# A change to a kernel

A Trainium2 kernel in raw Bass. Each change is traced through the code before it is run; then its result is given, and at the end why.

## The inputs

From the reference program:

~~~python
kernel_name = 'mk_gnn_preln_d1_gnn_r8_f166b4'
_drawn_inputs = setup_inputs
def setup_inputs(seed: int=0):
    np.random.seed(seed)
    _w = jnp.asarray
    def _rec_inputs():
        import jax
        import jax.numpy as jnp
        _gk = jax.random.key(seed)
        x = -0.000202 + 1 * jax.random.normal(jax.random.fold_in(_gk, 1), (12500, 64), jnp.float32)
        src = jax.random.randint(jax.random.fold_in(_gk, 2), (400000,), 0, 12500, jnp.int32)
        dst = jnp.minimum((12500 * jax.random.uniform(jax.random.fold_in(_gk, 3), (400000,)) ** 2.0).astype(jnp.int32), 99999)
        _o = jnp.argsort(dst, stable=True)
        src = src[_o]
        dst = dst[_o]
        edge_attr_16 = 0.000283511 + 1.00007 * jax.random.normal(jax.random.fold_in(_gk, 11), (400000, 16), jnp.float32)
        return (x, src, dst, edge_attr_16)
    x, src, dst, edge_attr_16 = _rec_inputs()
    def _L0_gnn_setup():
        import jax, jax.numpy as jnp
        import numpy as np
        N_NODES = 12500
        N_EDGES = 150000
        HIDDEN = 64
        EDGE_DIM = 16
        LN_EPS = 1e-06
        key = jax.random.key(seed)
        ks = jax.random.split(key, 10)
        node_features = jax.random.normal(ks[0], (N_NODES, HIDDEN), dtype=jnp.float32)
        edge_index = jax.random.randint(ks[1], (2, N_EDGES), 0, N_NODES, dtype=jnp.int64)
        edge_features = jax.random.normal(ks[2], (N_EDGES, EDGE_DIM), dtype=jnp.float32)
        s1 = 1.0 / np.sqrt(HIDDEN + EDGE_DIM)
        W1 = jax.random.normal(ks[3], (HIDDEN + EDGE_DIM, HIDDEN), dtype=jnp.float32) * s1
        b1 = jnp.zeros((HIDDEN,), dtype=jnp.float32)
        s2 = 1.0 / np.sqrt(HIDDEN)
        W2 = jax.random.normal(ks[4], (HIDDEN, HIDDEN), dtype=jnp.float32) * s2
        b2 = jnp.zeros((HIDDEN,), dtype=jnp.float32)
        s3 = 1.0 / np.sqrt(2 * HIDDEN)
        W3 = jax.random.normal(ks[5], (2 * HIDDEN, HIDDEN), dtype=jnp.float32) * s3
        b3 = jnp.zeros((HIDDEN,), dtype=jnp.float32)
        ln_scale = jnp.ones((HIDDEN,), dtype=jnp.float32)
        ln_bias = jnp.zeros((HIDDEN,), dtype=jnp.float32)
        return {'node_features': node_features, 'edge_features': edge_features, 'edge_index': edge_index, 'W1': W1, 'b1': b1, 'W2': W2, 'b2': b2, 'W3': W3, 'b3': b3, 'ln_scale': ln_scale, 'ln_bias': ln_bias}
    _L0_gnn_all = _L0_gnn_setup()
    _L0_gnn_in = {k: v for k, v in _L0_gnn_all.items() if k in ('W1', 'b1', 'W2', 'b2', 'W3', 'b3', 'ln_scale', 'ln_bias')}
    del _L0_gnn_all
    return {'x': x, 'src': src, 'dst': dst, 'edge_attr_16': edge_attr_16, 'L0_gnn_W1': _L0_gnn_in['W1'], 'L0_gnn_b1': _L0_gnn_in['b1'], 'L0_gnn_W2': _L0_gnn_in['W2'], 'L0_gnn_b2': _L0_gnn_in['b2'], 'L0_gnn_W3': _L0_gnn_in['W3'], 'L0_gnn_b3': _L0_gnn_in['b3'], 'L0_gnn_ln_scale': _L0_gnn_in['ln_scale'], 'L0_gnn_ln_bias': _L0_gnn_in['ln_bias']}
def setup_inputs(seed=0):
    import zlib
    import numpy as np
    out = dict(_drawn_inputs(seed))
    spreads = {'L0_gnn_b1': (0.0, 0.1),
     'L0_gnn_b2': (0.0, 0.1),
     'L0_gnn_b3': (0.0, 0.773),
     'L0_gnn_ln_scale': (1.0, 0.2),
     'L0_gnn_ln_bias': (0.0, 0.1)}
    factors = {}
    for name, (base, spread) in spreads.items():
        noise = np.random.default_rng([zlib.crc32(name.encode()), seed]).standard_normal(out[name].shape)
        drawn = base * np.exp(spread * noise) if base else spread * noise
        out[name] = jnp.asarray(drawn.astype(out[name].dtype))
    for name, factor in factors.items():
        out[name] = (out[name] * factor).astype(out[name].dtype)
    return out
~~~

## The kernel

This version passes the check below. Parts that the changes do not touch are left out, as marked.

~~~python
from contextlib import ExitStack
import concourse.bass as bass
from concourse import mybir
F32 = mybir.dt.float32
I32 = mybir.dt.int32
BF16 = mybir.dt.bfloat16
ALU = mybir.AluOpType
ACT = mybir.ActivationFunctionType
AX = mybir.AxisListType
P = 128
T = 5
SLOTS = 5
RAW = 10
W = 64
NP = 125
MAIN_P = 120
# ... lines 17 to 23 stand in the diff
HALVES = [(0, 7), (7, 13)]
TURN = 2
LN1_EPS = 1e-5
LN2_EPS = 1e-6
def gnn_layer(nc, x, src_t, side_t, side_row, dst_t, edge_t, side_edge_t, w1, b1, w2_t, b2, w3, b3, ln_scale, ln_bias, out):
    N, H = x.shape
    MAINS, KE, _ = edge_t.shape
    SIDES = side_edge_t.shape[0]
    NCH = MAINS + SIDES
# ... lines 33 to 35 left out
    STEPS = 2 * SLOTS
    SUPER = STEPS + 1
    DENSE = SIDES - RAW
    S = DENSE - 1
# ... lines 40 to 43 left out
    FINAL = NCH - 1
# ... lines 45 to 47 left out
    NJ = N // NP
    BJ = 2 * PAIRS
    NB = NJ // BJ
    FJ = UNIT * UNITS
    FB = NJ // FJ
# ... lines 53 to 58 left out
    q_dram = nc.dram_tensor("q_dram", (NP, NJ * H), F32, kind="Internal").ap()
# ... lines 60 to 65 left out
    out_v = out.rearrange("(p j) h -> p (j h)", p=NP)
    parts = [(0, MAIN_P), (MAIN_P, NP)]
    with ExitStack() as ctx:
        def sb(name, shape, dt=F32):
            return ctx.enter_context(nc.sbuf_tensor(name, shape, dt))
        def sem(name):
            return ctx.enter_context(nc.semaphore(name))
        region = sb("region", [P, 2 * NJ * H])
        xr = region[0:NP, 0:NJ * H]
        hq = region[:, NJ * H:2 * NJ * H]
        LANES = A1 * PIECES * G * H // 2
        lanes = region[:, 0:LANES].bitcast(BF16).rearrange("p (a c n) -> p a c n", a=A1, c=PIECES)
        at = LANES
        lane_hot = []
        for lo, hi in HALVES:
# ... lines 81 to 87 left out
        h_blk = sb("h_blk", [P, 2, BJ * H])
        hT = sb("hT", [P, 2, PAIRS, NP])
        raw_hT = sb("raw_hT", [P, (T + 1) // 2, P])
        sq = sb("sq", [NP, FJ * H])
        mean = sb("mean", [NP, NJ])
        total = sb("total", [NP, NJ])
        var = sb("var", [NP, NJ])
        std = sb("std", [NP, NJ])
        rstd = sb("rstd", [NP, NJ])
        w_edge = sb("w_edge", [KE + 1, T * H])
        w1_pair = sb("w1_pair", [P, 2 * H])
        w3_pair = sb("w3_pair", [P, 2 * H])
        w3a = sb("w3a", [2 * H, H])
# ... lines 101 to 107 stand in the diff
        scale_row = sb("scale_row", [NP, H])
        bias_row = sb("bias_row", [NP, H])
        eps = sb("eps", [P, 2])
        ident = sb("ident", [P, P])
        iota = sb("iota", [P, W])
# ... lines 113 to 116 left out
        rel = dst_all[:].bitcast(F32)
# ... lines 118 to 120 left out
        raw = sb("raw", [P, RAW * T * H])
# ... lines 122 to 126 left out
        msg = sb("msg", [P, 3, T, H + 1])
        hot = sb("hot", [P, T, W])
        sums_all = sb("sums_all", [P, N + W])
        sums = sums_all[0:H + 1, :]
# ... lines 131 to 141 left out
        first_tab = sb("first_tab", [1, NCH + 1], I32)
        low = sb("low", [P, T], I32)
        mask = sb("mask", [P, T, G])
# ... lines 145 to 157 stand in the diff
            return psum[:, b * BANK:(b + n) * BANK]
        ps_hT = [bank(2 * s, 2).rearrange("p (i n) -> p i n", n=P) for s in range(2)]
        ps_out = [bank(4 + 2 * s, 2) for s in range(2)]
        ps_base = bank(2, 2)
        ps_lo = bank(4, 2).rearrange("p (i n) -> p i n", n=P)
        ps_hi = bank(6, 2).rearrange("p (i n) -> p i n", n=P)
        ps_edge = [bank(0), bank(1), bank(2)]
        ps_seg = bank(3)
        ps_iota, ps_lane_key, ps_width = bank(4)[:, 0:W], bank(4)[:, W:W + A1], bank(4)[:, W + A1:W + A1 + 1]
        ps_q = bank(5, 2)
# ... lines 168 to 174 stand in the diff
        table_stored, r_stored, q_stored = sem("table_stored"), sem("r_stored"), sem("q_stored")
        hT_saved = [sem(f"hT_saved{s}") for s in range(2)]
        pad_zero, pad_stored = sem("pad_zero"), sem("pad_stored")
        q_back, last_q_back = sem("q_back"), sem("last_q_back")
        stage_landed, high_ready, rest_ready, middle_ready, lane_ready = (
            sem("stage_landed"), sem("high_ready"), sem("rest_ready"), sem("middle_ready"), sem("lane_ready"))
        key_landed = [sem(f"key_landed{s}") for s in range(2)]
        key_ready = [sem(f"key_ready{s}") for s in range(2)]
        low_ready, mask_ready = sem("low_ready"), sem("mask_ready")
        lane_hot_ready, burst_done, picked_ready, dense_ready, dense_z_ready = (
            sem("lane_hot_ready"), sem("burst_done"), sem("picked_ready"), sem("dense_ready"), sem("dense_z_ready"))
        edge_landed = [sem(f"edge_landed{s}") for s in range(MIX)]
        rows_landed = [sem(f"rows_landed{s}") for s in range(SLOTS)]
        ranges_landed, out_stored = sem("ranges_landed"), sem("out_stored")
        filled, consts, w_step, w_scaled = sem("filled"), sem("consts"), sem("w_step"), sem("w_scaled")
        summed, averaged, centred, squared, var_ready, std_ready, rstd_ready = (
            sem("summed"), sem("averaged"), sem("centred"), sem("squared"), sem("var_ready"), sem("std_ready"),
            sem("rstd_ready"))
        h_ready, r_ready = sem("h_ready"), sem("r_ready")
        turned, turned_copied, node_out, t_copied = (
            sem("turned"), sem("turned_copied"), sem("node_out"), sem("t_copied"))
        hT_back, q_out, q_ready = sem("hT_back"), sem("q_out"), sem("q_ready")
        wagg_ready, wagg_copied, tables_copied = sem("wagg_ready"), sem("wagg_copied"), sem("tables_copied")
        ends_ready, ends_turned, range_step, base_spread, tables_ready = (
            sem("ends_ready"), sem("ends_turned"), sem("range_step"), sem("base_spread"), sem("tables_ready"))
        idx_ready, u_ready, z_ready, msg_ready = sem("idx_ready"), sem("u_ready"), sem("z_ready"), sem("msg_ready")
        sums_zero = sem("sums_zero")
        hot_ready, rel_moved, seg_ready, sums_added, sums_whole = (
            sem("hot_ready"), sem("rel_moved"), sem("seg_ready"), sem("sums_added"), sem("sums_whole"))
        raw_summed, raw_averaged, raw_centred, raw_squared, raw_var_ready, raw_std_ready, raw_rstd_ready = (
            sem("raw_summed"), sem("raw_averaged"), sem("raw_centred"), sem("raw_squared"), sem("raw_var_ready"),
# ... lines 206 to 215 stand in the diff
                   (w_edge[KE:KE + 1, :].rearrange("a (t h) -> a t h", t=T),
                    b1.rearrange("(a t h) -> a t h", a=1, t=1).broadcast_to([1, T, H]))]
        for t in range(T):
            weights.append((w_edge[t * D:(t + 1) * D, t * H:(t + 1) * H], w1[H:H + D, :]))
        for tile, vec in ((b3_row, b3), (scale_row, ln_scale), (bias_row, ln_bias)):
            weights.append((tile[:], vec.rearrange("(a h) -> a h", a=1).broadcast_to([NP, H])))
        W_LANDED = 16 * len(weights)
        def block_cols(b):
            return bass.ds(b * (BJ * H), BJ * H)
        def saved_cols(b):
# ... lines 226 to 231 stand in the diff
            return vec.rearrange("p (j a) -> p j a", a=1).broadcast_to([parts_n, n, H])
        def over_j(row, n):
            return row.rearrange("p (a h) -> p a h", a=1).broadcast_to([NP, n, H])
        def by_node(cols):
            return cols.rearrange("p (j h) -> p j h", h=H)
        squares_at = (sq[:], h_blk[0:NP].rearrange("p s n -> p (s n)"))
# ... lines 238 to 247 left out
        def super_place(p):
            return 2 if p == SUPER - 1 else p % 2
# ... lines 250 to 252 left out
        KEY_PARTS = [(0, (T - 1) * P), ((T - 1) * P, T * P)]
# ... lines 254 to 261 left out
        def _(sp):
# ... lines 263 to 289 left out
            for lo, hi in parts:
                sp.dma_start(out_v[lo:hi, :], xr[lo:hi, :]).then_inc(r_stored, 16)
# ... lines 292 to 304 left out
            def load_key(b, part):
                lo, hi = KEY_PARTS[part]
                sp.dma_start(key[:, lo:hi],
                             side_row[bass.ds(b, 1), lo:hi].broadcast_to([P, hi - lo])).then_inc(key_landed[part], 16)
            def next_key(b, d):
                if d in (2 * T - 3, STEPS - 1):
                    sp.wait_ge(lane_hot_ready, b * STEPS + d + 1)
# ... lines 312 to 318 stand in the diff
                    if k == 2:
                        sp.wait_ge(q_ready, i + 1)
                        for lo, hi in parts:
                            sp.dma_start(q_dram[lo:hi, block_cols(i)], q_blk[lo:hi, :]).then_inc(q_stored, 16)
# ... lines 323 to 350 left out
            sp.wait_ge(raw_turned, RAW)
            for j in range(PRE):
                n = SLOTS * RAW + j
# ... lines 354 to 360 stand in the diff
                    d = step_at(p)
                    if d is None:
                        refill_side(s + RAW, super_chunk(s, p))
# ... lines 364 to 366 left out
                    if not last:
                        next_key(s + 1, d)
            with sp.Fori(0, S - 1) as s:
# ... lines 370 to 376 stand in the diff
            nc.gpsimd.memset(w_edge[:], 0.0).then_inc(filled, 1)
            nc.gpsimd.memset(w1_pair[:], 0.0).then_inc(filled, 1)
            nc.gpsimd.memset(eps[:, 0:1], LN1_EPS).then_inc(filled, 1)
# ... lines 380 to 382 left out
            nc.gpsimd.memset(ident[:], 0.0).then_inc(consts, 1)
            pool.wait_ge(consts, 1)
            nc.gpsimd.affine_select(out=ident[:], in_=ident[:], compare_op=ALU.not_equal, fill=1.0, base=0,
                                    pattern=[[-1, P]], channel_multiplier=1).then_inc(consts, 1)
            nc.gpsimd.iota(iota[:], pattern=[[1, W]], base=0, channel_multiplier=0,
                           allow_small_or_imprecise_dtypes=True).then_inc(consts, 1)
            nc.gpsimd.memset(ones[:], 1.0).then_inc(consts, 1)
            nc.gpsimd.memset(zero_row, 0.0).then_inc(consts, 1)
# ... lines 391 to 396 stand in the diff
            for r in range(RAW):
                for t in range(T):
                    tile = r * T + t
                    nc.gpsimd.indirect_dma_start(
                        out=raw[:, (r * T + t) * H:(r * T + t + 1) * H], out_offset=None, in_=x,
                        in_offset=bass.IndirectOffsetOnAxis(ap=side_all[:, tile:tile + 1], axis=0),
                    ).then_inc(raw_landed, 16)
            pool.wait_ge(table_stored, 16 * 2 * NB)
            def gather(n, k):
                pool.wait_ge(idx_ready, n + 1)
                pool.nop(nofuse=True)
                for t in range(T):
                    nc.gpsimd.indirect_dma_start(
                        out=rows[:, k, t * H:(t + 1) * H], out_offset=None, in_=table[0:N, :],
                        in_offset=bass.IndirectOffsetOnAxis(ap=idx[:, k, t:t + 1], axis=0),
                    ).then_inc(rows_landed[k], 16)
            with pool.Fori(0, MAINS // SLOTS) as i:
                for k in range(SLOTS):
# ... lines 415 to 425 stand in the diff
                act.wait_ge(centred, g + 1)
                if g >= 2:
                    act.wait_ge(var_ready, g - 1)
                nc.scalar.activation(squares_at[g % 2], hq[0:NP, final_cols(g)], ACT.Square).then_inc(squared, 1)
            act.wait_ge(var_ready, FB)
            act.wait_ge(filled, 5)
            nc.scalar.activation(std[:], var[:], ACT.Sqrt, bias=eps[0:NP, 0:1], scale=1.0 / H).then_inc(std_ready, 1)
            def copy_turned(i, s, first):
# ... lines 434 to 437 left out
                nc.scalar.copy(hT[:, s, :, :], ps_hT[s][:, 0:PAIRS, 0:NP]).then_inc(turned_copied, 1)
            def copy_products(i, s):
                act.wait_ge(node_out, 2 * i + s + 1)
                nc.scalar.copy(t_all[:, block_cols(2 * i + s)], ps_out[s][0:NP, 0:BJ * H]).then_inc(t_copied, 1)
# ... lines 442 to 454 left out
            for k in range(SLOTS):
                nc.scalar.copy(idx[:, k, :], src_all[:, k * T:(k + 1) * T]).then_inc(idx_ready, 1)
            act.wait_ge(table_stored, 16 * 2 * NB)
            nc.scalar.memzero(sums_all[:, 0:PAD]).then_inc(pad_zero, 1)
            nc.scalar.memzero(sums_all[0:H + 1, PAD:N + W]).then_inc(sums_zero, 1)
            for half in range(2):
# ... lines 461 to 463 left out
                nc.scalar.activation(raw_sq, raw[:, half * (RAW * T * H // 2):(half + 1) * (RAW * T * H // 2)],
                                     ACT.Square).then_inc(raw_squared, 1)
            act.wait_ge(raw_var_ready, 2)
# ... lines 467 to 478 stand in the diff
                                     ACT.Gelu_apprx_tanh).then_inc(msg_ready, 1)
                act.wait_ge(msg_ready, c + 1)
                nc.scalar.copy(idx[:, k, :], src_all[:, bass.ds((n + SLOTS) * T, T)]).then_inc(idx_ready, 1)
            def dense_message(b, at):
                act.wait_ge(dense_z_ready, b + 1)
                nc.scalar.activation(msg[:, at, :, 0:H], rows[:, SLOTS, :].rearrange("p (t h) -> p t h", h=H),
                                     ACT.Gelu_apprx_tanh).then_inc(msg_ready, 1)
# ... lines 486 to 489 left out
            def high_part(i, n):
                act.wait_ge(stage_landed, 16 * i + 16)
                nc.scalar.copy(lane_piece(i, n, 0), turned_stage(n)).then_inc(high_ready, 1)
            def middle_part(i, n):
                act.wait_ge(rest_ready, i + 1)
                nc.scalar.copy(lane_piece(i, n, 1), turned_stage(n)).then_inc(middle_ready, 1)
            def mixed_round(i, build=0, last=False):
# ... lines 497 to 506 left out
                if T % 2:
                    nc.scalar.copy(raw_hT[0:H, T // 2, :], ps_rawT[0:H, whole:whole + P]).then_inc(raw_copied, 1)
                act.wait_ge(raw_z_ready, i + 1)
                nc.scalar.activation(msg[:, place(SLOTS), :, 0:H],
                                     ps_edge[place(SLOTS)][:, 0:T * H].rearrange("p (t h) -> p t h", h=H),
                                     ACT.Gelu_apprx_tanh).then_inc(msg_ready, 1)
# ... lines 513 to 520 left out
            def super_round(s):
                for p in range(SUPER):
                    d = step_at(p)
                    if d is None:
                        dense_message(s, super_place(p))
                    else:
                        message(super_main(s, d), ring(MAIN0 + d), super_chunk(s, p), super_place(p))
# ... lines 528 to 548 stand in the diff
            pe.wait_ge(w_landed, W_LANDED)
            def turn(b, s):
                pe.wait_ge(h_ready, b + 1)
                for q in range(PAIRS):
                    last = nc.tensor.transpose(ps_hT[s][:, q, 0:NP], h_blk[0:NP, s, q * 2 * H:(q + 1) * 2 * H],
                                               ident[0:NP, 0:NP])
# ... lines 555 to 582 left out
            nc.tensor.matmul(ps_wagg[0:H + 1, 0:H], w2b[:], w3bc[:], start=True, stop=True).then_inc(wagg_ready, 1)
            pe.wait_ge(ranges_landed, 32)
            pe.wait_ge(consts, 4)
            for n in range(0, NCH, BANK):
                m = min(BANK, NCH - n)
# ... lines 588 to 594 stand in the diff
                                 stop=True).then_inc(u_ready, 1)
            def super_edge_part(s, d, at):
                edge_part(2 * s + (MAIN0 + d) // SLOTS, ring(MAIN0 + d), at)
            def dense_edge_part(b, at):
                pe.wait_ge(edge_landed[SLOTS], 16 * b + (16 * RAW + 16))
                nc.tensor.matmul(ps_edge[at][:, 0:T * H], edge[:, SLOTS, :], w_edge[:], start=True,
# ... lines 601 to 617 left out
            def load_first(c):
                return pe.value_load(first_tab[0:1, bass.ds(c, 1)], min_val=0, max_val=1 << 20)
            def load_end(c):
                return pe.value_load(first_tab[0:1, bass.ds(c + 1, 1)], min_val=1, max_val=1 << 20)
            def windows(at, c, first, end):
                with pe.Fori(first, end) as w:
                    pe.wait_ge(msg_ready, c + 1)
                    pe.wait_ge(hot_ready, w + 1)
                    pe.wait_ge(sums_added, w + 1)
                    for t in range(T):
                        last = nc.tensor.matmul(ps_seg[0:H + 1, 0:W], msg[:, at, t, :], hot[:, t, :],
                                                start=(t == 0), stop=(t == T - 1))
                    last.then_inc(seg_ready, 1)
# ... lines 631 to 636 left out
            def burst(b, d):
                t, half = d // 2, d % 2
                lo, hi = HALVES[half]
# ... lines 640 to 648 left out
            def mixed_round(i, last=False):
                end = load_first(mixed_chunk(i, 0))
                for k in range(MIX):
# ... lines 652 to 657 left out
                    first, end = end, load_end(mixed_chunk(i, k))
# ... lines 659 to 666 left out
            end = load_first(PRE0)
            for j in range(PRE):
                n = SLOTS * RAW + j + 1
                edge_part(n // SLOTS, ring(n), (j + 1) % 2)
                first, end = end, load_end(PRE0 + j)
# ... lines 672 to 674 left out
            def super_round(s, last=False):
                end = load_first(super_chunk(s, 0))
                for p in range(SUPER):
# ... lines 678 to 686 left out
                    first, end = end, load_end(super_chunk(s, p))
                    if d is not None:
                        burst(s + 1, d)
                    windows(super_place(p), super_chunk(s, p), first, end)
# ... lines 691 to 707 stand in the diff
                dve.wait_ge(squared, g + 1)
                nc.vector.tensor_reduce(var[:, g * FJ:(g + 1) * FJ], by_node(squares_at[g % 2]), AX.X,
                                        ALU.add).then_inc(var_ready, 1)
            for g in range(FB):
                js = slice(g * FJ, (g + 1) * FJ)
                dve.wait_ge(x_landed[g], 32)
                nc.vector.tensor_reduce(total[:, js], by_node(xr[:, final_cols(g)]), AX.X, ALU.add).then_inc(summed, 1)
                dve.wait_ge(summed, g + 1)
                nc.vector.tensor_scalar(mean[:, js], total[:, js], 1.0 / H, None, ALU.mult).then_inc(averaged, 1)
                dve.wait_ge(averaged, g + 1)
                nc.vector.tensor_tensor(by_node(hq[0:NP, final_cols(g)]), by_node(xr[:, final_cols(g)]),
                                        over_h(mean[:, js], FJ), ALU.subtract).then_inc(centred, 1)
# ... lines 720 to 724 left out
            nc.vector.reciprocal(rstd[:], std[:]).then_inc(rstd_ready, 1)
# ... lines 726 to 777 left out
            nc.vector.tensor_tensor(by_node(raw[:]), by_node(raw[:]), over_h(raw_mean[:], RAW * T, P),
                                    ALU.subtract).then_inc(raw_centred, 1)
            def sum_raw_squares(half):
                dve.wait_ge(raw_squared, half + 1)
                nc.vector.tensor_reduce(raw_var[:, half * (RAW * T // 2):(half + 1) * (RAW * T // 2)], by_node(raw_sq),
                                        AX.X, ALU.add).then_inc(raw_var_ready, 1)
            dve.wait_ge(ranges_landed, 32)
            dve.wait_ge(consts, 6)
            nc.vector.tensor_copy(base_tab[:], lo_row[:])
            nc.vector.tensor_tensor_scan(first_tab[:, 1:NCH + 1], count_row[:], zero_row, 0.0,
                                         ALU.add, ALU.add).then_inc(tables_ready, 1)
            sum_raw_squares(0)
            dve.wait_ge(base_spread, 1)
            nc.vector.tensor_tensor(
                rel.rearrange("p (c t) -> p c t", t=T), by_chunk,
                ps_base[:, 0:NCH].rearrange("p (c a) -> p c a", a=1).broadcast_to([P, NCH, T]),
                ALU.subtract).then_inc(tables_ready, 1)
            sum_raw_squares(1)
            dve.wait_ge(raw_std_ready, 1)
            nc.vector.reciprocal(raw_rstd[:], raw_std[:]).then_inc(raw_rstd_ready, 1)
# ... lines 798 to 805 stand in the diff
            def argument(r, k, c, at):
                dve.wait_ge(rows_landed[k], 16 * T * r + 16 * T)
                dve.wait_ge(u_ready, c + 1)
                nc.vector.tensor_tensor(rows[:, k, :], rows[:, k, :], ps_edge[at][:, 0:T * H],
                                        ALU.add).then_inc(z_ready, 1)
            def super_argument(s, d, c, at):
                argument(2 * s + (MAIN0 + d) // SLOTS, ring(MAIN0 + d), c, at)
            def one_hot(rel_c):
                nc.vector.tensor_tensor(
                    hot[:], rel_c.rearrange("p (t a) -> p t a", a=1).broadcast_to([P, T, W]), iota_t,
                    ALU.is_equal).then_inc(hot_ready, 1)
            def move(rel_c, w):
                dve.wait_ge(hot_ready, w + 1)
                nc.vector.tensor_tensor(rel_c, rel_c, ps_width.broadcast_to([P, T]), ALU.subtract).then_inc(rel_moved, 1)
            def add_window(base, n, w):
                start = nc.s_assert_within(
                    base + n * W, 0, N - 1,
                    skip_runtime_bounds_check_because="the last window starts at or below the highest dst")
                window = sums[:, bass.ds(start, W)]
                dve.wait_ge(seg_ready, w + 1)
                nc.vector.tensor_tensor(window, window, ps_seg[0:H + 1, 0:W], ALU.add).then_inc(sums_added, 1)
            def load_base(c):
                return dve.value_load(base_tab[0:1, bass.ds(c, 1)], min_val=0, max_val=N - 1)
            def load_end(c):
                return dve.value_load(first_tab[0:1, bass.ds(c + 1, 1)], min_val=1, max_val=1 << 20)
            def load_first(c):
                return dve.value_load(first_tab[0:1, bass.ds(c, 1)], min_val=0, max_val=1 << 20)
            def more_windows(rel_c, first, base, end):
                with dve.If(end > first + 1):
                    with dve.Fori(first + 1, end) as w:
                        dve.wait_ge(rel_moved, w)
                        one_hot(rel_c)
                        move(rel_c, w)
                        add_window(base, w - first, w)
# ... lines 840 to 860 left out
            def shift_key(b, part):
                lo, hi = KEY_PARTS[part]
# ... lines 863 to 865 left out
            def lane_one_hot(b, d):
                t, half = d // 2, d % 2
                lo, hi = HALVES[half]
# ... lines 869 to 883 left out
            def pick(b, t):
                dve.wait_ge(burst_done, b * STEPS + 2 * t + 2)
                dve.wait_ge(mask_ready, b + 1)
                wait_for(dve, dense_ready, b * T + t)
                picked_v = picked.rearrange("p (h a) -> p h a", a=G)
                nc.vector.tensor_tensor(
                    picked_v, ps_dense[t][:, 0:G * H].rearrange("p (h a) -> p h a", a=G),
                    mask[:, t, :].rearrange("p (h a) -> p h a", h=1).broadcast_to([P, H, G]),
                    ALU.mult).then_inc(picked_ready, 1)
                dve.wait_ge(picked_ready, b * T + t + 1)
                nc.vector.tensor_reduce(rows[:, SLOTS, t * H:(t + 1) * H], picked_v, AX.X,
                                        ALU.add).then_inc(dense_ready, 1)
            def dense_argument(b, c, at):
                dve.wait_ge(dense_ready, b * T + T)
                dve.wait_ge(u_ready, c + 1)
                nc.vector.tensor_tensor(rows[:, SLOTS, :], rows[:, SLOTS, :], ps_edge[at][:, 0:T * H],
                                        ALU.add).then_inc(dense_z_ready, 1)
            def mixed_round(i, build=0):
                c = mixed_chunk(i, 0)
                end, next_base = load_first(c), load_base(c)
                for k in range(MIX):
                    c = mixed_chunk(i, k)
                    first, base, end = end, next_base, load_end(c)
                    rel_c = rel[:, bass.ds(c * T, T)]
# ... lines 908 to 935 left out
            end, next_base = load_first(PRE0), load_base(PRE0)
            for j in range(PRE):
                c, n, d = PRE0 + j, SLOTS * RAW + j, j - (PRE - STEPS)
                first, base, end = end, next_base, load_end(c)
                rel_c = rel[:, c * T:(c + 1) * T]
# ... lines 941 to 953 left out
            def super_round(s, last=False):
                c = super_chunk(s, 0)
                end, next_base = load_first(c), load_base(c)
                for p in range(SUPER):
                    c, d = super_chunk(s, p), step_at(p)
# ... lines 959 to 964 stand in the diff
                        lane_one_hot(s + 1, d + 1)
                    elif not last:
                        shift_key(s + 2, 0)
                        lane_one_hot(s + 2, 0)
                    if d == 0:
                        pick(s, T - 1)
                    elif d is not None and d % 2 == 0:
                        pick(s + 1, d // 2 - 1)
                    if d == 3:
# ... lines 974 to 979 stand in the diff
                        super_argument(s + 1, 0, c + 1, 0)
# ... lines 981 to 1031 stand in the diff
    import numpy as np
    import concourse.bacc as bacc
    from concourse.bass_utils import run_bass_kernel_spmd
    x, src, dst, edge_attr = (np.asarray(a) for a in (x, src, dst, edge_attr_16))
# ... lines 1036 to 1062 left out
~~~

## The check

Each version is built for the chip and then run in the instruction-level simulator with its race detector on. The run must end, and the outputs must be finite and agree with the reference within bounds. A version can fail by a data race, a semaphore race, a deadlock, NaN or inf, wrong values, a read of memory that it has not written, or a refusal by the build. The simulator fills memory that was never written with NaN and refuses most reads of bytes that still belong to an earlier tile. The race detector takes semaphore waits and drains, with what follows from them, as order. Queue order serves between TensorE's matmuls and transposes, except in the row-tile case below; on another engine it does not order a compute instruction's write after an earlier compute instruction's read, whatever the distance. It also counts as data races, when nothing orders them, two engines on one PSUM bank and 32-partition quadrant, reads included; two matmuls from different row tiles of one tiling mode into one bank and quadrant; and two Pool instructions in which different Q7 cores both read or both write the same 16 partitions, the cores being counted from each operand's start partition. A wait on an engine's compute instruction covers its earlier compute instructions. Most reads of SBUF or PSUM bytes last written under another tensor's name are refused, padding included.

## Change 1, to the kernel above

~~~diff
--- before.py
+++ after.py
@@ -17,7 +17,7 @@
 PAIRS = 5
 UNIT = 10
 UNITS = 2
-UPDS = 3
+QUADS = [(0, 4), (4, 8), (8, 11), (11, 13)]
 BANK = 512
 G = 8
 A1 = 13
@@ -101,7 +101,7 @@
         w3b = sb("w3b", [H, H])
         w3bc = sb("w3bc", [H, H])
         w2b = sb("w2b", [H, H + 1])
-        w_agg = sb("w_agg", [H + 1, H])
+        w_agg = sb("w_agg", [H + 1, 2, 2 * H])
         wsum = sb("wsum", [P, 4])
         b3_row = sb("b3_row", [NP, H])
         b3_c = sb("b3_c", [NP, H])
@@ -145,13 +145,24 @@
         lane_key = sb("lane_key", [P, A1])
         width = sb("width", [P, 1])
         big = sb("big", [P, RAW * T * H // 2 + NCH])
-        agg_in = sums[:, 0:N].rearrange("k (p j) -> k j p", p=NP)
         raw_sq = big[:, 0:RAW * T * H // 2]
         zero_row = big[0:1, RAW * T * H // 2:RAW * T * H // 2 + NCH]
         raw_h = h_blk[:, 0, 0:T * H]
         q_blk = h_blk[0:NP, 1, :]
-        y_blk = [raw[0:NP, 0:FJ * H], raw[0:NP, FJ * H:2 * FJ * H], big[0:NP, 0:FJ * H],
-                 h_blk[0:NP].rearrange("p s n -> p (s n)"), region[0:NP, 0:FJ * H]]
+        QJ = 8
+        GROUPS = QUADS[-1][1]
+        q_cols = [min((g + 1) * QJ, NJ) // 2 - g * QJ // 2 for g in range(GROUPS)]
+        y_js = [(lo * QJ, min(hi * QJ, NJ)) for lo, hi in QUADS]
+        YB = len(QUADS)
+        h_flat = h_blk[:].rearrange("p s n -> p (s n)")
+        y_home = [raw, big, region, h_flat]
+        y_blk = [y_home[i][0:NP, 0:(hi - lo) * H] for i, (lo, hi) in enumerate(y_js)]
+        LATE = 2
+        last_hot = h_flat[:, (y_js[-1][1] - y_js[-1][0]) * H:(y_js[-1][1] - y_js[-1][0]) * H + T * W].rearrange(
+            "p (t w) -> p t w", w=W)
+        y_sq = region[0:NP, 4096:4096 + 4 * QJ * H]
+        yT = [region[:, 6144 + n * BANK:6144 + (n + 1) * BANK] for n in range(3)]
+        sums_v = sums[:, 0:N].rearrange("k (p q two) -> k two q p", p=NP, two=2)
         RAW_PAIRS = [(q, min(2 * H, (T - 2 * q) * H)) for q in range((T + 1) // 2)]
         psum = ctx.enter_context(nc.psum_tensor("psum", [P, 8 * BANK], F32))
         def bank(b, n=1):
@@ -168,7 +179,11 @@
         ps_rawT = bank(7)
         ps_wagg = bank(1)
         ps_dense = [bank(5), bank(6), bank(5), bank(6), bank(7)]
-        ps_upd = [bank(b, 2) for b in (0, 2, 5)]
+        ps_last = bank(6)
+        ps_yT = [bank(0), bank(1)]
+        ps_y = [bank(2), bank(3), bank(5)]
+        ps_scale = bank(4)[0:NP, 2 * W:2 * W + H]
+        ps_rstd = bank(4)[0:NP, 2 * W + H:2 * W + H + NJ]
         x_landed = [sem(f"x_landed{s}") for s in range(FB)]
         w_landed, dst_landed, src_landed = sem("w_landed"), sem("dst_landed"), sem("src_landed")
         first_src_landed, raw_landed = sem("first_src_landed"), sem("raw_landed")
@@ -206,10 +221,11 @@
             sem("raw_std_ready"), sem("raw_rstd_ready"))
         raw_h_ready, raw_turned, raw_copied, raw_z_ready = (
             sem("raw_h_ready"), sem("raw_turned"), sem("raw_copied"), sem("raw_z_ready"))
+        yT_ready, yT_copied, last_hot_ready = sem("yT_ready"), sem("yT_copied"), sem("last_hot_ready")
         upd_ready, y_ready, y_squared, var2_ready, std2_ready, rstd2_ready = (
             sem("upd_ready"), sem("y_ready"), sem("y_squared"), sem("var2_ready"),
             sem("std2_ready"), sem("rstd2_ready"))
-        normed, shifted, gelu_ready = sem("normed"), sem("shifted"), sem("gelu_ready")
+        normed, shifted, last_shifted, gelu_ready = sem("normed"), sem("shifted"), sem("last_shifted"), sem("gelu_ready")
         weights = [(w3a[0:H, :], w3[0:H, :]), (w3a[H:2 * H, :], w3[0:H, :]), (w3b[:], w3[H:2 * H, :]),
                    (w2b[:, 0:H], w2_t), (w2b[:, H:H + 1], b2.rearrange("(k a) -> k a", a=1)),
                    (w1_pair[0:H, 0:H], w1[0:H, :]), (w1_pair[H:2 * H, H:2 * H], w1[0:H, :]),
@@ -226,6 +242,9 @@
             return bass.ds(b * (PAIRS * NP), PAIRS * NP)
         def flat_hT(s):
             return hT[:, s, :, :].rearrange("p i n -> p (i n)")
+        def y_cols(i):
+            lo, hi = y_js[i]
+            return bass.ds(lo * H, (hi - lo) * H)
         def final_cols(i):
             return bass.ds(i * (FJ * H), FJ * H)
         def over_h(vec, n, parts_n=NP):
@@ -312,7 +331,7 @@
                     load_key(b + 1, d == STEPS - 1)
             def load_q(i, landed):
                 for lo, hi in parts:
-                    sp.dma_start(y_blk[i][lo:hi, :], q_dram[lo:hi, final_cols(i)]).then_inc(landed, 16)
+                    sp.dma_start(y_blk[i][lo:hi, :], q_dram[lo:hi, y_cols(i)]).then_inc(landed, 16)
             def mixed_round(i, build=0, last=False):
                 for k in range(SLOTS):
                     refill(i * SLOTS + k, k, mixed_chunk(i, k))
@@ -354,7 +373,7 @@
                 refill(n, ring(n), PRE0 + j)
                 if j >= PRE - STEPS:
                     next_key(0, j - (PRE - STEPS))
-                if j % 2 == 0 and j // 2 < FB - 1:
+                if j % 2 == 0 and j // 2 < YB and j // 2 != LATE:
                     load_q(j // 2, q_back)
             def super_round(s, last=False):
                 for p in range(SUPER):
@@ -370,7 +389,7 @@
                 super_round(s)
             super_round(S - 1, last=True)
             sp.wait_ge(burst_done, STEPS * DENSE)
-            load_q(FB - 1, last_q_back)
+            load_q(LATE, last_q_back)
         @block.gpsimd
         def _(pool):
             nc.gpsimd.memset(edge[:], 1.0).then_inc(filled, 1)
@@ -391,6 +410,7 @@
             nc.gpsimd.memset(first_tab[:, 0:1], 0).then_inc(consts, 1)
             nc.gpsimd.memset(msg[:, :, :, H:H + 1], 1.0).then_inc(consts, 1)
             nc.gpsimd.memset(width[:], float(W)).then_inc(consts, 1)
+            nc.gpsimd.memset(w_agg[:], 0.0).then_inc(consts, 1)
             nc.gpsimd.iota(lane_key[:], pattern=[[1, A1]], base=0, channel_multiplier=A1,
                            allow_small_or_imprecise_dtypes=True).then_inc(consts, 1)
             pool.wait_ge(first_src_landed, 16)
@@ -415,11 +435,22 @@
                     gather(i * SLOTS + k, k)
             for k in range(MAINS % SLOTS):
                 gather(MAINS - MAINS % SLOTS + k, k)
+            def shift(i):
+                lo, hi = y_js[i]
+                pool.wait_ge(normed, 2 * i + 2)
+                nc.gpsimd.tensor_tensor(by_node(y_blk[i]), by_node(y_blk[i]), over_j(bias_row[:], hi - lo),
+                                        ALU.add).then_inc(shifted, 1)
+            def add_to_out(i):
+                pool.wait_ge(gelu_ready, i + 1)
+                nc.gpsimd.dma_start(out_v[:, y_cols(i)], y_blk[i], accum_op=ALU.add).then_inc(out_stored, 16)
             pool.wait_ge(r_stored, 32)
-            for i in range(FB):
-                pool.wait_ge(gelu_ready, i + 1)
-                nc.gpsimd.dma_start(out_v[:, final_cols(i)], y_blk[i], accum_op=ALU.add).then_inc(out_stored, 16)
-            pool.wait_ge(out_stored, 16 * FB)
+            shift(0)
+            shift(1)
+            add_to_out(0)
+            shift(2)
+            for i in range(1, YB):
+                add_to_out(i)
+            pool.wait_ge(out_stored, 16 * YB)
         @block.scalar
         def _(act):
             for g in range(FB):
@@ -467,12 +498,15 @@
             nc.scalar.activation(raw_std[:], raw_var[:], ACT.Sqrt, bias=eps[:, 0:1],
                                  scale=1.0 / H).then_inc(raw_std_ready, 1)
             act.wait_ge(wagg_ready, 1)
-            nc.scalar.copy(w_agg[:], ps_wagg[0:H + 1, 0:H]).then_inc(wagg_copied, 1)
-            act.wait_ge(consts, 9)
+            act.wait_ge(consts, 10)
+            for n in range(2):
+                nc.scalar.copy(w_agg[:, n, n * H:(n + 1) * H], ps_wagg[0:H + 1, 0:H]).then_inc(wagg_copied, 1)
+            act.wait_ge(consts, 10)
             act.wait_ge(range_step, 2)
             nc.scalar.copy(ps_iota, iota[:]).then_inc(tables_copied, 1)
             nc.scalar.copy(ps_lane_key, lane_key[:]).then_inc(tables_copied, 1)
             nc.scalar.copy(ps_width, width[:]).then_inc(tables_copied, 1)
+            nc.scalar.copy(ps_scale, scale_row[:]).then_inc(tables_copied, 1)
             def message(n, k, c, at):
                 act.wait_ge(z_ready, n + 1)
                 nc.scalar.activation(msg[:, at, :, 0:H], rows[:, k, :].rearrange("p (t h) -> p t h", h=H),
@@ -528,21 +562,48 @@
             with act.Fori(0, S) as s:
                 super_round(s)
             dense_message(S, 0)
-            def gelu(i):
-                act.wait_ge(shifted, i + 1)
-                nc.scalar.activation(y_blk[i], y_blk[i], ACT.Gelu_apprx_tanh).then_inc(gelu_ready, 1)
-            for i in range(FB):
-                act.wait_ge(y_ready, (i + 1) * UNITS)
+            def copy_yT(g):
+                act.wait_ge(yT_ready, g + 1)
+                if g >= 3:
+                    act.wait_ge(upd_ready, g - 2)
+                n = q_cols[g] * NP
+                nc.scalar.copy(yT[g % 3][:, 0:n], ps_yT[g % 2][:, 0:n]).then_inc(yT_copied, 1)
+            def square(i):
+                lo, hi = y_js[i]
+                act.wait_ge(y_ready, QUADS[i][1])
                 if i:
                     act.wait_ge(var2_ready, i)
-                nc.scalar.activation(sq[:], y_blk[i], ACT.Square).then_inc(y_squared, 1)
+                nc.scalar.activation(y_sq[:, 0:(hi - lo) * H], y_blk[i], ACT.Square).then_inc(y_squared, 1)
+            def root(i):
+                js = slice(*y_js[i])
                 act.wait_ge(var2_ready, i + 1)
-                js = slice(i * FJ, (i + 1) * FJ)
                 nc.scalar.activation(std[:, js], var[:, js], ACT.Sqrt, bias=eps[0:NP, 1:2],
                                      scale=1.0 / H).then_inc(std2_ready, 1)
-                if i:
-                    gelu(i - 1)
-            gelu(FB - 1)
+            def gelu(i):
+                if i < YB - 1:
+                    act.wait_ge(shifted, i + 1)
+                else:
+                    act.wait_ge(last_shifted, 1)
+                nc.scalar.activation(y_blk[i], y_blk[i], ACT.Gelu_apprx_tanh).then_inc(gelu_ready, 1)
+            for n in range(0, 6):
+                copy_yT(n)
+            square(0)
+            copy_yT(6)
+            root(0)
+            for n in range(7, 10):
+                copy_yT(n)
+            square(1)
+            copy_yT(10)
+            root(1)
+            for n in range(11, 13):
+                copy_yT(n)
+            square(2)
+            root(2)
+            gelu(0)
+            square(3)
+            root(3)
+            for n in range(1, 4):
+                gelu(n)
         @block.tensor
         def _(pe):
             pe.wait_ge(consts, 2)
@@ -588,7 +649,7 @@
                 last = nc.tensor.matmul(ps_base[:, n:n + m], ones[:], lo_row[:, n:n + m], start=True, stop=True)
             last.then_inc(base_spread, 1)
             pe.wait_ge(tables_ready, 2)
-            pe.wait_ge(wagg_copied, 1)
+            pe.wait_ge(wagg_copied, 2)
             def edge_part(r, k, at):
                 pe.wait_ge(edge_landed[k], 16 * r + 16)
                 nc.tensor.matmul(ps_edge[at][:, 0:T * H], edge[:, k, :], w_edge[:], start=True,
@@ -691,17 +752,37 @@
             with pe.Fori(0, S - 1) as s:
                 super_round(s)
             super_round(S - 1, last=True)
-            windows(0, FINAL, load_first(FINAL), load_end(FINAL))
-            def updates(g):
-                if g >= UPDS:
-                    pe.wait_ge(y_ready, g - UPDS + 1)
-                for j in range(UNIT):
-                    last = nc.tensor.matmul(ps_upd[g % UPDS][0:NP, j * H:(j + 1) * H], agg_in[:, g * UNIT + j, :],
-                                            w_agg[:], start=True, stop=True)
+            first, end = load_first(FINAL), load_end(FINAL)
+            pe.wait_ge(msg_ready, FINAL + 1)
+            pe.wait_ge(last_hot_ready, 1)
+            for t in range(T):
+                last = nc.tensor.matmul(ps_last[0:H + 1, 0:W], msg[:, 0, t, :], last_hot[:, t, :],
+                                        start=(t == 0), stop=(t == T - 1))
+            last.then_inc(seg_ready, 1)
+            windows(0, FINAL, first + 1, end)
+            def products_of(g):
+                if g >= 2:
+                    pe.wait_ge(yT_copied, g - 1)
+                for n in range(2):
+                    last = nc.tensor.matmul(ps_yT[g % 2][:, 0:q_cols[g] * NP], w_agg[:, n, :],
+                                            sums_v[:, n, g * (QJ // 2):g * (QJ // 2) + q_cols[g], :],
+                                            start=(n == 0), stop=(n == 1))
+                last.then_inc(yT_ready, 1)
+            def turn_back(g):
+                pe.wait_ge(yT_copied, g + 1)
+                if g >= 3:
+                    pe.wait_ge(y_ready, g - 2)
+                for q in range(q_cols[g]):
+                    last = nc.tensor.transpose(ps_y[g % 3][0:NP, q * 2 * H:(q + 1) * 2 * H],
+                                               yT[g % 3][:, q * NP:(q + 1) * NP], ident[:])
                 last.then_inc(upd_ready, 1)
             pe.wait_ge(sums_whole, 1)
-            for g in range(FB * UNITS):
-                updates(g)
+            products_of(0)
+            products_of(1)
+            for g in range(GROUPS):
+                turn_back(g)
+                if g + 2 < GROUPS:
+                    products_of(g + 2)
         @block.vector
         def _(dve):
             def sum_x_squares(g):
@@ -798,8 +879,8 @@
             dve.wait_ge(raw_rstd_ready, 1)
             dve.wait_ge(tables_ready, 2)
             dve.wait_ge(sums_zero, 1)
-            dve.wait_ge(consts, 9)
-            dve.wait_ge(tables_copied, 3)
+            dve.wait_ge(consts, 10)
+            dve.wait_ge(tables_copied, 4)
             dve.wait_ge(src_landed, 32)
             dve.wait_ge(pad_stored, 16)
             iota_t = ps_iota.rearrange("p (a w) -> p a w", a=1).broadcast_to([P, T, W])
@@ -959,6 +1040,12 @@
                     first, base, end = end, next_base, load_end(c)
                     rel_c = rel[:, bass.ds(c * T, T)]
                     one_hot(rel_c)
+                    if last and p + 1 == SUPER:
+                        last_one_hot()
+                        super_argument(s, d, c, super_place(p))
+                        pick(s + 1, T - 1)
+                        dense_argument(s + 1, FINAL, 0)
+                        last_base, last_end = load_base(FINAL), load_end(FINAL)
                     if d is None:
                         make_mask(s + 1)
                     elif d < STEPS - 1:
@@ -974,6 +1061,8 @@
                         shift_key(s + 1, 1)
                     if p + 1 == TURN:
                         dense_argument(s, c + 1, super_place(TURN))
+                    elif last and p + 2 == SUPER:
+                        pass
                     elif p + 1 < SUPER:
                         super_argument(s, step_at(p + 1), c + 1, super_place(p + 1))
                     elif not last:
@@ -981,51 +1070,80 @@
                     if p + 1 < SUPER:
                         next_base = load_base(c + 1)
                     move(rel_c, first)
-                    if last and p + 1 == SUPER:
-                        pick(s + 1, T - 1)
-                        dense_argument(s + 1, FINAL, 0)
                     add_window(base, 0, first)
                     more_windows(rel_c, first, base, end)
+                if last:
+                    last_windows(end, last_base, last_end)
+            last_rel = rel[:, FINAL * T:(FINAL + 1) * T]
+            def last_one_hot():
+                nc.vector.tensor_tensor(
+                    last_hot, last_rel.rearrange("p (t a) -> p t a", a=1).broadcast_to([P, T, W]), iota_t,
+                    ALU.is_equal).then_inc(last_hot_ready, 1)
+            def last_windows(first, base, end):
+                dve.wait_ge(last_hot_ready, 1)
+                nc.vector.tensor_tensor(last_rel, last_rel, ps_width.broadcast_to([P, T]),
+                                        ALU.subtract).then_inc(rel_moved, 1)
+                dve.sem_inc(hot_ready, 1)
+                start = nc.s_assert_within(
+                    base, 0, N - 1,
+                    skip_runtime_bounds_check_because="the last window starts at or below the highest dst")
+                window = sums[:, bass.ds(start, W)]
+                dve.wait_ge(seg_ready, first + 1)
+                nc.vector.tensor_tensor(window, window, ps_last[0:H + 1, 0:W], ALU.add).then_inc(sums_added, 1)
+                more_windows(last_rel, first, base, end)
             with dve.Fori(0, S - 1) as s:
                 super_round(s)
             super_round(S - 1, last=True)
-            first, base, end = load_first(FINAL), load_base(FINAL), load_end(FINAL)
-            rel_c = rel[:, FINAL * T:(FINAL + 1) * T]
-            one_hot(rel_c)
-            move(rel_c, first)
-            add_window(base, 0, first)
-            more_windows(rel_c, first, base, end)
             windows = dve.value_load(first_tab[0:1, NCH:NCH + 1], min_val=NCH, max_val=1 << 20)
             dve.wait_ge(sums_added, windows + 1)
             dve.sem_inc(sums_whole, 1)
-            def add_updates(i):
-                if i == 0:
-                    dve.wait_ge(q_back, 32 * (FB - 1))
-                if i == FB - 1:
+            def add_update(g):
+                i = [lo <= g < hi for lo, hi in QUADS].index(True)
+                if g == 0:
+                    dve.wait_ge(q_back, 32 * (YB - 1))
+                if g == QUADS[LATE][0]:
                     dve.wait_ge(last_q_back, 32)
-                for u in range(UNITS):
-                    g = i * UNITS + u
-                    y = y_blk[i][:, u * UNIT * H:(u + 1) * UNIT * H]
-                    dve.wait_ge(upd_ready, g + 1)
-                    nc.vector.tensor_tensor(y, y, ps_upd[g % UPDS][0:NP, 0:UNIT * H], ALU.add).then_inc(y_ready, 1)
-            def normalise(i):
-                y, js = by_node(y_blk[i]), slice(i * FJ, (i + 1) * FJ)
+                at = (g - QUADS[i][0]) * QJ * H
+                y = y_blk[i][:, at:at + q_cols[g] * 2 * H]
+                dve.wait_ge(upd_ready, g + 1)
+                nc.vector.tensor_tensor(y, y, ps_y[g % 3][0:NP, 0:q_cols[g] * 2 * H], ALU.add).then_inc(y_ready, 1)
+            def variance(i):
+                lo, hi = y_js[i]
+                y, js = by_node(y_blk[i]), slice(lo, hi)
+                dve.wait_ge(y_squared, i + 1)
+                nc.vector.tensor_reduce(var[:, js], by_node(y_sq[:, 0:(hi - lo) * H]), AX.X,
+                                        ALU.add).then_inc(var2_ready, 1)
+            def scale(i):
+                lo, hi = y_js[i]
+                y, js = by_node(y_blk[i]), slice(lo, hi)
                 dve.wait_ge(std2_ready, i + 1)
-                nc.vector.reciprocal(rstd[:, js], std[:, js]).then_inc(rstd2_ready, 1)
+                nc.vector.reciprocal(ps_rstd[:, js], std[:, js]).then_inc(rstd2_ready, 1)
                 dve.wait_ge(rstd2_ready, i + 1)
-                nc.vector.tensor_tensor(y, y, over_h(rstd[:, js], FJ), ALU.mult).then_inc(normed, 1)
+                nc.vector.tensor_tensor(y, y, over_h(ps_rstd[:, js], hi - lo), ALU.mult).then_inc(normed, 1)
                 dve.wait_ge(normed, 2 * i + 1)
-                nc.vector.tensor_tensor(y, y, over_j(scale_row[:], FJ), ALU.mult).then_inc(normed, 1)
-                dve.wait_ge(normed, 2 * i + 2)
-                nc.vector.tensor_tensor(y, y, over_j(bias_row[:], FJ), ALU.add).then_inc(shifted, 1)
-            for i in range(FB):
-                add_updates(i)
-                if i:
-                    normalise(i - 1)
-                dve.wait_ge(y_squared, i + 1)
-                nc.vector.tensor_reduce(var[:, i * FJ:(i + 1) * FJ], by_node(sq[:]), AX.X,
-                                        ALU.add).then_inc(var2_ready, 1)
-            normalise(FB - 1)
+                nc.vector.tensor_tensor(y, y, over_j(ps_scale, hi - lo), ALU.mult).then_inc(normed, 1)
+            def last_shift():
+                i, (lo, hi) = YB - 1, y_js[-1]
+                dve.wait_ge(normed, 2 * YB)
+                nc.vector.tensor_tensor(by_node(y_blk[i]), by_node(y_blk[i]), over_j(bias_row[:], hi - lo),
+                                        ALU.add).then_inc(last_shifted, 1)
+            for n in range(0, 6):
+                add_update(n)
+            variance(0)
+            add_update(6)
+            scale(0)
+            for n in range(7, 10):
+                add_update(n)
+            variance(1)
+            add_update(10)
+            scale(1)
+            for n in range(11, 13):
+                add_update(n)
+            variance(2)
+            variance(3)
+            scale(2)
+            scale(3)
+            last_shift()
 _INS = ["x", "src_t", "side_t", "side_row", "dst_t", "edge_t", "side_edge_t", "w1", "b1", "w2_t", "b2", "w3", "b3", "ln_scale", "ln_bias"]
 def kernel(x, src, dst, edge_attr_16, L0_gnn_W1, L0_gnn_b1, L0_gnn_W2, L0_gnn_b2, L0_gnn_W3, L0_gnn_b3,
            L0_gnn_ln_scale, L0_gnn_ln_bias):
~~~

### Trace

1. Hunks in order.
- `QUADS` replaces `UPDS`; `w_agg` grows to [65, 2, 128].
- `y_blk` now lies in raw, big, region and h_blk. New names: `last_hot` in h_blk, `y_sq` and `yT` in region, and `sums_v`.
- PSUM: `ps_last` is bank 6, `ps_yT` banks 0 and 1, `ps_y` banks 2, 3 and 5. `ps_scale` and `ps_rstd` lie in bank 4.
- New semaphores: `yT_ready`, `yT_copied`, `last_hot_ready`, `last_shifted`.
- SP loads q in four parts, the late one after the bursts.
- Pool zeroes `w_agg` (consts reaches 10), shifts three parts and stores four.
- ACT makes two w_agg copies, a scale copy and a new tail.
- PE gives FINAL's first window its own matmuls into `ps_last`, then a product and transpose tail.
- DVE builds the last one-hot early, moves the p=10 argument, adds `last_windows` and has a new tail.

2. Shapes. NJ = 100 and QJ = 8, so `q_cols` is 4 for g = 0..11 and 50-48 = 2 for g = 12. `y_js` is (0,32), (32,64), (64,88), (88,100), giving 2048, 2048, 1536 and 768 columns. `raw` has 3200 columns. `big` has 1600+NCH, with 625 chunks of 640 edges: 2225. `h_flat` has 1280, and `last_hot` takes 768..1088. `y_sq` takes 4096..6144 and `yT` 6144..7680 of region's 12800. All fit.

3. Does `y_blk[1]` hit `zero_row`? It covers big 1600..2048 on partition 0. The scan reads `zero_row` before `raw_rstd`, which precedes the raw turns, and SP loads after `sp.wait_ge(raw_turned, RAW)`. A wait on an engine's compute instruction covers its earlier compute instructions, so the overlap is harmless.

4. `w_agg`: Pool's memset is within the ten consts, and ACT has `act.wait_ge(consts, 10)` before its copies. PE has `pe.wait_ge(wagg_copied, 2)`. Closed.

5. Tail ring. `products_of(0)` and `products_of(1)` run free. g=2 needs `yT_copied` 1, g=12 needs 11. ACT's `copy_yT(3)` needs `upd_ready` 1, `copy_yT(12)` needs 10. `turn_back(3)` needs `y_ready` 1, `turn_back(12)` needs 10. ACT copies 0..5 and then squares at `y_ready` 4; DVE adds 0..5 first, needing copies up to 5. DVE's `variance(0)` follows `square(0)`, `scale(0)` follows `root(0)`, and add 7 comes after that. No cycle is seen. `square(2)` needs `y_ready` 11 and `var2_ready` 2, both reached. `square(3)` needs 13 and `var2_ready` 3, and `variance(2)` precedes `variance(3)`.

6. Operands in the tail. `ps_scale` and `ps_rstd` are each the only PSUM input of their DVE instruction, with y in SBUF. ACT's last bank 4 write is counted by `tables_copied` 4, which DVE waits on. Pool's shift has only SBUF operands, after `normed` 2i+2.

7. The moved argument. At p=9 the last round passes. At p=10 DVE does one_hot, `last_one_hot()`, then `super_argument`, `pick(s + 1, T - 1)` and `dense_argument`. PE's burst for d=9 stands before `windows` for p=10, and its lane one-hot was built at p=9. PE's edge part lines are left out. Nothing printed makes PE need `seg_ready` first, so no hang is seen here.

8. `ps_last` in bank 6 was `ps_dense[3]`. Its reader, `pick(s+1, 3)`, is at p=9, before `last_one_hot` on DVE. PE waits `last_hot_ready` 1, which covers that read. Bank 6 is clear.

9. Counts around FINAL. Let F be FINAL's first window index, so the last window of chunk NCH-2 is F-1. PE's `windows` raises `seg_ready` to F, the new matmuls to F+1. `dve.sem_inc(hot_ready, 1)` takes hot_ready to F+1, and the new move takes rel_moved to F+1. The next one-hot would give F+2, which PE's window F+1 waits for. The counts agree.

10. `windows(0, FINAL, first + 1, end)` has no trips when FINAL has one window. The DVE twin is guarded by `dve.If(end > first + 1)`, PE's is not. If an empty Fori ran its body, PE would wait on `hot_ready` F+2 for ever. The builder's rule is not printed, so this stays open and is not used.

11. What orders two additions into `sums`? For an ordinary window w, DVE waits `seg_ready` w+1. PE raises that only after `pe.wait_ge(sums_added, w + 1)`, which, with the count one ahead (final total `windows + 1`), means addition w-1 has finished. So one order between successive DVE additions comes through PE.

12. The new FINAL matmuls wait on `msg_ready` FINAL+1 and `last_hot_ready` 1 only. Both come from work issued at p=10 before `add_window(base, 0, first)`. The preceding PE loop's last wait was `sums_added` F, which covers additions through F-2. Therefore `seg_ready` F+1 can be reached while addition F-1 is pending.

13. DVE between the two additions: `dve.wait_ge(last_hot_ready, 1)` (long met), the subtraction on `last_rel`, the `sem_inc`, then `dve.wait_ge(seg_ready, first + 1)`. None names `sums_added`, and `rel_moved` of the new move is not waited before the add. The next `sums_added` wait comes after the last add.

14. Do the bytes overlap? The edges are sorted by dst, and the chunk index appears to run in that order (the host code is left out). Near the top the density is about 400000/(2*12500) = 16 edges a node, so a 640-edge chunk spans about 40 nodes while a window is 64 wide. A chunk NCH-2 window starting about 40 below FINAL's base shares some 24 columns on all 65 partitions. The later `tensor_tensor(window, window, ...)` reads and writes columns which addition F-1 read and wrote. DVE queue order does not order a write after an earlier read under the check. The Trainium skill's VectorE page likewise says the drain gap does not make same-engine read-after-write safe. Lines after `more_windows` are left out, but the printed body of that helper adds no such wait when there is one window.

15. Weighing: the strongest finding is the missing `sums_added` order before the last window's addition in `last_windows`. It is met before the tail. The possible empty-loop hang ranks second, since it hangs on an unprinted rule. The forecast is a data race on `sums` between DVE's last two additions.

Verdict before the run: it fails with a data race (chance of passing: 22 in 100).

### Result

The version failed with a data race.

~~~text
RaceCondition: Single-core race (core 0)
READ(sums_all) without proper synchronization with prior op WRITE(sums_all) which is DVE instruction #3813, but this READ is only synchronized with DVE instructions through #3811.
Prior Instruction I-8180 : DVE TensorTensor out=[dt.float32@sums_all_set:R[DVE_tmp_8183][[12564, 65], [1, 64]]] in=[dt.float32@sums_all_set:R[DVE_tmp_8183][[12564, 65], [1, 64]], dt.float32@psum_set+1536:[[4096, 65], [1, 64]]] op=AluOpType.add  update:S[sums_added]++1
Current Instruction I-8220 : DVE TensorTensor out=[dt.float32@sums_all_set:R[DVE_tmp_8223][[12564, 65], [1, 64]]] in=[dt.float32@sums_all_set:R[DVE_tmp_8223][[12564, 65], [1, 64]], dt.float32@psum_set+3072:[[4096, 65], [1, 64]]] op=AluOpType.add  update:S[sums_added]++1
~~~

## Trying a fix

Steps 12 and 13 found it: I-8180, DVE #3813, adds `ps_seg` (PSUM offset 1536, bank 3); I-8220 adds `ps_last` (3072, bank 6), ordered only through #3811. `last_windows` has to wait for `sums_added` `first + 1`, the count that addition `first - 1` brings.

~~~diff
--- before.py
+++ after.py
@@ -1090,4 +1090,5 @@
                 window = sums[:, bass.ds(start, W)]
                 dve.wait_ge(seg_ready, first + 1)
+                dve.wait_ge(sums_added, first + 1)
                 nc.vector.tensor_tensor(window, window, ps_last[0:H + 1, 0:W], ALU.add).then_inc(sums_added, 1)
                 more_windows(last_rel, first, base, end)
~~~

With the count one ahead, `sums_added` reaches `first + 1` when the preceding addition has finished, and DVE has already issued it, so the new wait orders both reads and writes of `sums` without a cycle. Later windows stay ordered by PE's own `sums_added` wait. What remains is the rule for an empty `pe.Fori` after FINAL's first window, and the tail, which the first message may have hidden; both lower the chance somewhat. Chance of passing: 84 in 100.

The patched version deadlocked.

~~~text
DeadlockException: Deadlock detected!
simulate(): machine quiescent with 22 timeline(s) still parked — deadlock:
  core 0 I-1555: parked on SemWait { wait: SyncWait { sync_type: semaphore, id: 197, ant_name: Some("yT_ready"), wait_mode: sem_ge_imm, wait_value: Some(1), wait_reg: None }, receive_overhead_ns: 8 }
  core 0 I-1557: parked on DeviceAcquire { device: Engine { engine: Activation, component: WAIT_STAGE }, role: OTHER, parts: DeviceParts { mask: 65535, mode: 0 } }
  core 0 I-1559: parked on DeviceAcquire { device: Engine { engine: Activation, component: WAIT_STAGE }, role: OTHER, parts: DeviceParts { mask: 65535, mode: 0 } }
  core 0 I-1561: parked on DeviceAcquire { device: Engine { engine: Activation, component: WAIT_STAGE }, role: OTHER, parts: DeviceParts { mask: 65535, mode: 0 } }
[cut]
~~~

### A second try, on top of the first

The first fault is gone and one that it hid now shows. In the printed part, ACT's I-1555 waits for `yT_ready` 1, which `products_of(0)` raises; the rest is cut. That product waits only for `sums_whole` and PE's earlier work. I-8220 ran before, so FINAL's first matmuls had finished. With F the first window, the new addition takes `sums_added` to F+2, enough for DVE if FINAL has one window. PE then enters the change's `windows(0, FINAL, first + 1, end)` with equal bounds. If that Fori runs its body once, PE waits for `hot_ready` F+2, while DVE stops at F+1 because `more_windows` has an `If`. This is the likely stall, step 10's open point. PE needs the same guard; an extra DVE count would only admit a false window.

~~~diff
--- before.py
+++ after.py
@@ -760,5 +760,6 @@
                                         start=(t == 0), stop=(t == T - 1))
             last.then_inc(seg_ready, 1)
-            windows(0, FINAL, first + 1, end)
+            with pe.If(end > first + 1):
+                windows(0, FINAL, first + 1, end)
             def products_of(g):
                 if g >= 2:
~~~

PE and DVE then test the same table entries and skip or run FINAL's further windows together: with one window PE goes on to `sums_whole`, with more the counts continue from F+1. The condition is the form that DVE already builds. The remaining risks are that the stall lies elsewhere, since the message is cut, and faults in the tail, which neither run has reached: its bank and slot order was traced without a cycle. Chance of passing: 82 in 100.

The patched version passed the check.

The pass confirms both patches together: the wait orders the last two additions into `sums`, and the guard lets PE reach the tail, whose order the check now accepts. No run tested the guard without the wait, and the patched version was not run on a chip. This is a cure; the change keeps `ps_last` and its early matmuls. DVE alone holds FINAL's first addition until the preceding one has finished. No other printed `windows` call starts at `first + 1`.

## Why change 1 failed

The rule, from the stated check, is that DVE queue order does not order an addition after an earlier one on shared bytes; a wait or a drain, or what follows from them, must. Before the change FINAL also used `windows(0, FINAL, ...)`, so `pe.wait_ge(sums_added, w + 1)` preceded the matmuls whose `seg_ready` the DVE awaited. That protected it. `dve.wait_ge(sums_added, first + 1)` supplies the completion again.

The second rule is borne out by the last two runs and stated by no printed line: PE's `Fori` over loaded bounds that are equal does not skip its body. The printed part of the deadlock message does not show where PE was parked, but the guard is the only difference between those runs, and it changes what PE does only where FINAL has no further window. Before the change PE's loop over FINAL started at `first`, so its first window was a real trip, and DVE's loop over the rest was already inside an `If`. Peeling that trip on PE made an empty range possible there.

The Trainium skill's VectorE page measures stale same-engine reads with no semaphore, but says one intervening DVE op removes them. The subtraction on `last_rel` stands between, so harm of the race is not settled.

The trace in hindsight. Steps 11 to 13 decided the first result, with the counts F, F-2 and F+1 correct on recount. The estimate of some 24 shared columns (64 - 40 = 24) in step 14 fits the reported conflict, but the message gives the starts as registers, so it does not show that number. Step 7 rested partly on left-out edge part lines, and step 14 on left-out host code for chunk order.

Step 10 named the second fault and left it open; the race was reported first and hid it. The deadlock, and the pass once the guard was added, bear that doubt out. An `If` on the DVE side with none on PE's was reason to weigh it more. PE did not reach step 5's tail until the version with both patches ran, and its finding of no cycle then held.

To carry over. When one trip of a loop is peeled onto its own buffer and its old waits are dropped, check each read-modify-write on the consumer's engine for order that used to come through the other engine's wait, and count which earlier addition the remaining waits cover. Then check that the rest of the loop, which may now be empty, is guarded on every engine that runs it.
